# A change to a kernel

A Trainium2 kernel in raw Bass. Each change is traced through the code before it is run; then its result is given, and at the end why.

## The inputs

From the reference program:

~~~python
kernel_name = 'mk_adaln_ffn_d1_seqx_r8_f6dec9'
~~~

The reference program's inputs, by name, type and shape:

~~~text
x: float32 [128, 32, 256]
cond_1024: float32 [128, 128]
L0_cond_W3: float32 [128, 256]
L0_cond_b3: float32 [256]
L0_cond_W2: float32 [256, 256]
L0_cond_b2: float32 [256]
L0_ffn_gate_weight: float32 [64, 256]
L0_ffn_inv_mapping: int32 [8, 8]
L0_ffn_mask_up_W: float32 [8, 256, 8]
L0_ffn_gate_W: float32 [8, 176, 256]
L0_ffn_gate_qa: float32 [8, 8, 8, 256]
L0_ffn_gate_qb: float32 [8, 8, 176, 8]
L0_ffn_gate_scale: float32 [8, 176]
L0_ffn_up_W: float32 [8, 176, 256]
L0_ffn_up_qa: float32 [8, 8, 8, 256]
L0_ffn_up_qb: float32 [8, 8, 176, 8]
L0_ffn_up_scale: float32 [8, 176]
L0_ffn_down_W: float32 [8, 256, 176]
L0_ffn_down_qa: float32 [8, 8, 8, 176]
L0_ffn_down_qb: float32 [8, 8, 256, 8]
L0_ffn_down_scale: float32 [8, 256]
L0_ffn_sh_gate_W: float32 [352, 256]
L0_ffn_sh_up_W: float32 [352, 256]
L0_ffn_sh_down_W: float32 [256, 352]
~~~

## The kernel

This version passes the check below. Parts that the changes do not touch are left out, as marked.

~~~python
from contextlib import ExitStack, nullcontext
import concourse.bass as bass
from concourse import mybir
F32 = mybir.dt.float32
F32R = mybir.dt.float32r
I32 = mybir.dt.int32
ALU = mybir.AluOpType
ACT = mybir.ActivationFunctionType
AX = mybir.AxisListType.X
P = 128
BATCH, SEQ, H, COND = 128, 32, 256, 128
TOKENS = BATCH * SEQ
CH = 512
NCH = TOKENS // CH
CB = CH // SEQ
TT = CH // P
KH = H // P
E, F, K, R, TOPK = 64, 8, 8, 8, 6
KR = K * R
I = 176
TAIL = I - P
CW = KR + TAIL
ISH = 2 * I
SB = [(0, ISH - 2 * P), (ISH - 2 * P, P), (ISH - P, P)]
ROUTER = slice(P - E // 2, P)
assert SB[0][1] == ROUTER.start
XA, XGA, XC, XUB, XW = 0, P, 2 * P, 2 * P + CW, 3 * P + CW
QB = KH * XW
QGA, QGC, QUC, QUB = QB, QB + P, QB + P + CW, QB + P + 2 * CW
QW = 2 * P + 2 * CW
DN = QB + QW
SPLIT = DN + 2 * H
PIECES = NCH - 2
PW = -(-SPLIT // (2 * PIECES)) * 2
SPLITW = PW * PIECES
ADR = SPLITW
MU = ADR + 2 * KR
RAWW = MU + KH * P
SGW = 3 * 2 * P
BW2, BSG, BSD = 0, KH * H, KH * H + KH * SGW
BOOT = BSD + 3 * H
CONSTS = P + 3
NEG = -1.0e9
GONE = -3.0e38
ABSENT = 3.0e38
class Unit:
    def __init__(self, e, c, k, p, w):
        self.e, self.c, self.k, self.p, self.w = e, c, k, p, w
        self.now, self.last, self.same = k + 1, k + p, k
def steps(eng):
    def unit(i, t, j=0):
        return Unit(i * 2 + t // NCH, j * 2 + t % NCH, i * NCH + (j + t // 2), t % 2, (t // NCH) % 2)
    yield None, unit(0, 0), unit(0, 1), (0, None), None
    pairs = F // 2
    with eng.Fori(0, pairs) as i:
        for t0 in (0, NCH):
            with eng.Fori(0, (NCH - 2) // 2) as j:
                for t in (t0 + 1, t0 + 2):
                    yield unit(i, t - 1, j), unit(i, t, j), unit(i, t + 1, j), (t, j), i < pairs - 1
            for t in (t0 + NCH - 1, t0 + NCH):
                yield unit(i, t - 1), unit(i, t), unit(i, t + 1), (t, None), i < pairs - 1
def build(nc, xT, condT, W3, vecs, consts, inv, boot, raw_d, scale_d, outT):
    soft_d = nc.dram_tensor("soft_scratch", (NCH * (E + F), CH), F32, kind="Internal").ap()
    packed_d = nc.dram_tensor("packed_scratch", (NCH * 3 * E, CH), F32, kind="Internal").ap()
    with ExitStack() as ctx:
        def sb(name, cols, dt=F32):
            return ctx.enter_context(nc.sbuf_tensor(name, [P, cols], dt))
        def carve(arena, sizes):
            out, at = [], 0
            for n in sizes:
                out.append(arena[:, at:at + n])
                at += n
            assert at <= arena.shape[1], (at, arena.shape)
            return out
        y = sb("y", KH * TOKENS)[:, :].rearrange("p (k t) -> p k t", k=KH)
        hs = sb("h_split", 2 * KH * TOKENS, F32R)[:, :].rearrange("p (s k t) -> p s k t", s=2, k=KH)
# ... lines 77 to 87 left out
        b3s, b2s = vec[:, 0:KH], vec[:, KH:2 * KH]
        tail2 = sb("tail_hi_lo", CH, F32R)
        RA = sb("arena_r", 16 * CH + 2 * SPLITW, F32R)
        FA = sb("arena_f", 13 * CH)
        used = 2 * KH * CH + CH + 5 * TT * E + TT * (E + F) + TT * E + 2 * CH + TT * 8 + 2 * TT + 2 * TT * F + KH * CB
        LEFT = 13 * CH - used - CH
        (W2s, SGs, SDs, xcs, hSs, sfs) = carve(
            RA, [2 * KH * H, 2 * KH * SGW, 2 * 3 * H, 2 * KH * CH, 3 * 2 * CH, 2 * CH])
        W2s = W2s.rearrange("p (s k m) -> p s k m", s=2, k=KH)
        SGs = SGs.rearrange("p (s k m) -> p s k m", s=2, k=KH)
        SDs = SDs.rearrange("p (s b m) -> p s b m", s=2, b=3)
        xcs = xcs.rearrange("p (s k t) -> p s k t", s=2, k=KH)
# ... lines 100 to 104 left out
        xc = xc_.rearrange("p (k t) -> p k t", k=KH)
        hf = hf_.rearrange("p (k t) -> p k t", k=KH)
# ... lines 107 to 116 left out
        ap, sA, sC, mA, mC, adc, adp = f2[6:13]
        PS = ctx.enter_context(nc.psum_tensor("ps", [P, 8, CH], F32))
        pC, pA, pB, pG, pad, pa = (PS[:, n, :] for n in range(6))
        pY = PS[:, 6:8, :]
        APK = slice(P - 32, P - 32 + 3 * K)
        TAILS = slice(KR, CW)
        def sem(name):
            return ctx.enter_context(nc.semaphore(name))
        def sems(names):
            return [sem(n) for n in names.split()]
        def pairs(names):
            return [[sem(n + "_even"), sem(n + "_odd")] for n in names.split()]
        (q_in, consts_in, x_in, w2_in, sg_in, sd_in, raw_in, soft_out, y_out) = sems(
            "q_in consts_in x_in w2_in sg_in sd_in raw_in soft_out y_out")
        (inv_f, inv_n, inv_w, inv_c, onehot_ok, q_mm, q_ok, boot_hi, w2_lo, boot_lo) = sems(
            "inv_f inv_n inv_w inv_c onehot_ok q_mm q_ok boot_hi w2_lo boot_lo")
        (vsum_ok, xsum_ok, xc_ok, xc_hi, xc_lo, h_mm, hf_ok, h_hi, h_lo, rl_zero, rl_cp, tl_mm, lg_ok) = sems(
            "vsum_ok xsum_ok xc_ok xc_hi xc_lo h_mm hf_ok h_hi h_lo rl_zero rl_cp tl_mm lg_ok")
        (top_ok, absent_ok, rep_ok, dl_ok, ex_ok, sm_ok, rs_ok, wsel_ok, wn_ok, wT_mm, wT_cp, fl_mm) = sems(
            "top_ok absent_ok rep_ok dl_ok ex_ok sm_ok rs_ok wsel_ok wn_ok wT_mm wT_cp fl_mm")
        (z_neg, z_all, tot_ok, gm_ok, z_sub, z_exp, gs_ok, gr_ok, soft_ok, sT_mm, sT_cp, s_hi, s_lo) = sems(
            "z_neg z_all tot_ok gm_ok z_sub z_exp gs_ok gr_ok soft_ok sT_mm sT_cp s_hi s_lo")
        (sg_mm, s_sil, s_mul, s_ahi, s_alo, sy_mm, sy_add) = sems("sg_mm s_sil s_mul s_ahi s_alo sy_mm sy_add")
        a_mm, gA_mm, gB_mm, gC_mm, ad_mm, y_mm = pairs("a_mm gA_mm gB_mm gC_mm ad_mm y_mm")
        ap_ok, vg_lo, vu_lo, ad_sum, adp_ok, ad_lo, mulA, loA, mulC, loC, y_add = pairs(
            "ap_ok vg_lo vu_lo ad_sum adp_ok ad_lo mulA loA mulC loC y_add")
        vg_hi, vu_hi, xg_hi, xu_hi, ad_cp, silA, ad_hi, hiA, silC, hiC, thiC, tloC = pairs(
            "vg_hi vu_hi xg_hi xu_hi ad_cp silA ad_hi hiA silC hiC thiC tloC")
        scA, scC, wexp_in, wdn_in, scl_in, pk_in, pka_in = pairs("scA scC wexp_in wdn_in scl_in pk_in pka_in")
        (foldQ, foldR, piece_hi, piece_lo, adw_hi, adw_lo, g_mm, g_hi, a3_ok, g3g_ok, g3u_ok, zeros_ok) = sems(
            "foldQ foldR piece_hi piece_lo adw_hi adw_lo g_mm g_hi a3_ok g3g_ok g3u_ok zeros_ok")
        def f32(v):
            return v.bitcast(F32)
        def when(eng, t, steps_, cond):
            return eng.If(cond) if t in steps_ else nullcontext()
        def real(e):
            if isinstance(e, int):
                return e
            return nc.s_assert_within(e, 0, F - 1, skip_runtime_bounds_check_because="left out in the last pair")
        def chunks(eng, body):
            body(0, True, False)
            with eng.Fori(1, NCH - 1) as c:
                body(c, False, False)
            body(NCH - 1, False, True)
# ... lines 161 to 171 left out
            def load_split(e):
                e = real(e)
                sp.dma_start(raw[:, 0:SPLITW], raw_d[bass.ds(e * P, P), 0:SPLITW]).then_inc(raw_in, 16)
                row = scale_d[bass.ds(e, 1), :]
                sp.dma_start(scb[:, :], bass.AP(row.tensor, row.offset, [[0, P], [1, QW + H]])).then_inc(raw_in, 16)
            def load_rest(e):
                sp.dma_start(raw[:, ADR:RAWW], raw_d[bass.ds(real(e) * P, P), ADR:RAWW]).then_inc(raw_in, 16)
# ... lines 179 to 183 left out
            def store(c):
                sp.wait_ge(sT_cp, c + 1)
                sp.dma_start(soft_d[bass.ds(c * (E + F), E + F), :], sTs[0:E + F, :]).then_inc(soft_out, 16)
                sp.wait_ge(s_hi, c + 1)
                sp.dma_start(packed_d[bass.ds(c * 3 * E, E), :], f32(sfs[0:E, 0, :])).then_inc(soft_out, 16)
                sp.dma_start(packed_d[bass.ds(c * 3 * E + 2 * E, E), :], f32(sfs[0:E, 0, :])).then_inc(soft_out, 16)
                sp.wait_ge(s_lo, c + 1)
                sp.dma_start(packed_d[bass.ds(c * 3 * E + E, E), :], f32(sfs[0:E, 1, :])).then_inc(soft_out, 16)
            def next_split(e):
                sp.wait_ge(piece_hi, e * PIECES)
                sp.wait_ge(piece_lo, e * PIECES)
                sp.wait_ge(g_mm, e)
                load_split(e)
            def next_rest(e):
                sp.wait_ge(adw_hi, e)
                sp.wait_ge(adw_lo, e)
                load_rest(e)
# ... lines 201 to 253 left out
        def _(pe):
            def product(out, parts, first=True, last=True):
                for n, (lhsT, rhs) in enumerate(parts):
                    mm = pe.matmul(out, lhsT, rhs, start=first and n == 0, stop=last and n == len(parts) - 1)
                return mm
            def three(w_hi, w_lo, v_hi, v_lo):
                return [(w_hi, v_hi), (w_lo, v_hi), (w_hi, v_lo)]
            pe.wait_ge(q_in, 16 * 3)
            for m in range(KH):
                mm = product(PS[:, 2, m * BATCH:(m + 1) * BATCH], [(W3s[:, m * P:(m + 1) * P], cTs)])
            mm.then_inc(q_mm, 1)
            def h_products(c):
                pe.wait_ge(xc_hi, c + 1)
                pe.wait_ge(xc_lo, c + 1)
                pe.wait_ge(hf_ok, c)
                for m in range(KH):
                    ms = slice(m * P, (m + 1) * P)
                    mm = product(PS[:, m, :], [x for k in range(KH) for x in
                                               three(W2s[:, 0, k, ms], W2s[:, 1, k, ms], xcs[:, 0, k, :], xcs[:, 1, k, :])])
                mm.then_inc(h_mm, 1)
            def h_of(c):
                return [[hs[:, s, k, bass.ds(c * CH, CH)] for k in range(KH)] for s in (0, 1)]
            pe.wait_ge(boot_hi, 1)
            pe.wait_ge(w2_lo, 1)
            h_products(0)
            pe.wait_ge(consts_in, 16 * 2)
            pe.wait_ge(onehot_ok, 1)
            pe.wait_ge(boot_hi, 3)
            pe.wait_ge(boot_lo, 2)
            def shared_up(c, b):
                hh, hl = h_of(c)
                pe.wait_ge(s_mul, c * 3 + b)
                if b == 1:
                    pe.wait_ge(rl_cp, c + 1)
                for g in (0, 1):
                    ms = slice((2 * b + g) * P, (2 * b + g + 1) * P)
                    mm = product(PS[:, 4 + g, :], [x for k in range(KH) for x in
                                                     three(SGs[:, 0, k, ms], SGs[:, 1, k, ms], hh[k], hl[k])])
                mm.then_inc(sg_mm, 1)
            def shared_down(c, b):
                n = SB[b][1]
                pe.wait_ge(s_ahi, c * 3 + b + 1)
                pe.wait_ge(s_alo, c * 3 + b + 1)
                if b == 0:
                    pe.wait_ge(sy_add, c)
                for m in range(KH):
                    ms = slice(m * P, (m + 1) * P)
                    mm = product(PS[:, 6 + m, :], three(SDs[0:n, 0, b, ms], SDs[0:n, 1, b, ms],
                                                        hSs[0:n, b, 0, :], hSs[0:n, b, 1, :]),
                                 first=b == 0, last=b == 2)
                mm.then_inc(sy_mm, 1)
            def gather(c):
                pe.wait_ge(wT_cp, c + 1)
                for j in range(TT // 2):
                    mm = product(PS[:, 3, (TT // 2 + j) * P:(TT // 2 + j + 1) * P],
                                 [(wTs[:, j * P:(j + 1) * P], onehot[:, :])])
                mm.then_inc(fl_mm, 1)
            def groups_to_rows(c):
                pe.wait_ge(soft_ok, c + 1)
                pe.wait_ge(tot_ok, c + 1)
                pe.wait_ge(sT_cp, c)
                for j in range(TT):
                    mm = pe.transpose(PS[0:E + F, 2, j * P:(j + 1) * P], st[:, j, :], eye)
                mm.then_inc(sT_mm, 1)
            def g_products(e, bank):
                pe.wait_ge(raw_in, e * 48 + 48)
                pe.wait_ge(a3_ok, e)
                pe.wait_ge(g3g_ok, e)
                pe.wait_ge(g3u_ok, e)
                product(bank[:, 0:XW], [(raw[:, MU + k * P:MU + (k + 1) * P], raw[:, k * XW:(k + 1) * XW])
                                        for k in range(KH)]).then_inc(g_mm, 1)
            def phase1(c, first, last):
                pe.wait_ge(h_hi, c + 1)
                pe.wait_ge(h_lo, c + 1)
                shared_up(c, 0)
                if not first:
                    gather(c - 1)
                    shared_down(c - 1, 2)
                pe.wait_ge(rl_cp, c + 1)
                pe.wait_ge(tot_ok, c)
                pe.wait_ge(z_all, c)
                for j in range(TT):
                    mm = pe.transpose(PS[:, 3, j * P:(j + 1) * P], RLs[:, j * P:(j + 1) * P], eye)
                mm.then_inc(tl_mm, 1)
                shared_up(c, 1)
                if last:
                    pe.wait_ge(hf_ok, NCH)
                    g_products(0, pA)
                else:
                    h_products(c + 1)
                shared_up(c, 2)
                shared_down(c, 0)
                if not first and not last:
                    groups_to_rows(c - 1)
                shared_down(c, 1)
                if last:
                    groups_to_rows(c - 1)
                pe.wait_ge(wn_ok, c + 1)
                pe.wait_ge(lg_ok, c + 1)
                for j in range(TT // 2):
                    mm = pe.transpose(PS[:, 3, j * P:(j + 1) * P], wsel[:, 2 * j:2 * j + 2, :], eye)
                mm.then_inc(wT_mm, 1)
            chunks(pe, phase1)
            def w(n, s, at, width=P, rows=slice(0, P)):
                return Wt[n.w][rows, s, at:at + width]
            def from_h(n, at, width=P):
                hh, hl = h_of(n.c)
                return [x for k in range(KH) for x in
                        three(w(n, 0, k * XW + at, width), w(n, 1, k * XW + at, width), hh[k], hl[k])]
            def adapters_in(n, fresh):
                if fresh:
                    pe.wait_ge(piece_hi, n.e * PIECES + PIECES)
                    pe.wait_ge(piece_lo, n.e * PIECES + PIECES)
                    pe.wait_ge(a3_ok, n.e + 1)
                pe.wait_ge(ap_ok[1 - n.p], n.last)
                product(pa, from_h(n, XA), last=False)
                pe.wait_ge(pka_in[n.p], n.same * 16 + 16)
                product(pa, [(A3[APK, n.w, :], Xg[n.p][APK, :])], first=False).then_inc(a_mm[n.p], 1)
            def down_adapter(n, fresh):
                if fresh:
                    pe.wait_ge(adw_hi, n.e + 1)
                    pe.wait_ge(adw_lo, n.e + 1)
                pe.wait_ge(hiA[n.p], n.now)
                pe.wait_ge(loA[n.p], n.now)
                pe.wait_ge(thiC[n.p], n.now)
                pe.wait_ge(tloC[n.p], n.now)
                pe.wait_ge(ad_sum[1 - n.p], n.last)
                product(pad, [(ADt[0:CW, n.w, 1, :], tail2[0:CW, :]),
                              (ADt[:, n.w, 0, :], Ahi[n.p]), (ADt[:, n.w, 0, :], Alo[n.p])]).then_inc(ad_mm[n.p], 1)
# ... lines 383 to 448 left out
        def _(act):
            def copy(out, in_):
                return act.activation(out, in_, ACT.Copy)
            act.dma_start(cTs, condT).then_inc(q_in, 16)
            act.dma_start(vec[:, :], vecs).then_inc(q_in, 16)
            act.dma_start(cst[:, :], consts).then_inc(consts_in, 16)
            act.dma_start(invs, bass.AP(inv.tensor, 0, [[0, P], [1, E]])).then_inc(consts_in, 16)
            act.wait_ge(w2_in, 16)
            copy(W2s[:, 0].rearrange("p k m -> p (k m)"), raw[:, BW2:BSG]).then_inc(boot_hi, 1)
            def condition_high(c):
                act.wait_ge(xc_ok, c + 1)
                act.wait_ge(h_mm, c)
                copy(xcs[:, 0], xc).then_inc(xc_hi, 1)
            def h_high(c):
                act.wait_ge(h_mm, c + 1)
                act.wait_ge(h_hi, c)
                act.wait_ge(h_lo, c)
                for m in range(KH):
                    last = act.activation(hf[:, m, :], PS[:, m, :], ACT.Relu, bias=b2s[:, m:m + 1])
                last.then_inc(hf_ok, 1)
                act.wait_ge(hf_ok, c + 1)
                copy(hs[:, 0, :, bass.ds(c * CH, CH)], hf).then_inc(h_hi, 1)
            condition_high(0)
            act.wait_ge(sg_in, 16)
            copy(SGs[:, 0].rearrange("p k m -> p (k m)"), raw[:, BSG:BSD]).then_inc(boot_hi, 1)
            act.wait_ge(sd_in, 16)
            copy(SDs[:, 0].rearrange("p b m -> p (b m)"), SDraw).then_inc(boot_hi, 1)
            act.wait_ge(boot_hi, 3)
            act.wait_ge(boot_lo, 2)
            h_high(0)
            def shared_silu(c, b):
                n = SB[b][1]
                act.wait_ge(sg_mm, c * 3 + b + 1)
                act.wait_ge(s_mul, c * 3 + b)
                act.activation(sS[0:n, :], PS[0:n, 4, :], ACT.Silu).then_inc(s_sil, 1)
            def shared_high(c, b, first):
                n = SB[b][1]
                act.wait_ge(s_mul, c * 3 + b + 1)
                if not first:
                    act.wait_ge(sy_mm, c * 3 + b - 2)
                copy(hSs[0:n, b, 0, :], mS[0:n, :]).then_inc(s_ahi, 1)
            def routed_rows(c):
                act.wait_ge(wT_mm, c + 1)
                act.wait_ge(fl_mm, c)
                copy(wTs, PS[:, 3, 0:TT * E]).then_inc(wT_cp, 1)
            def groups_exp(c):
                act.wait_ge(z_sub, c + 1)
                act.activation(z, z, ACT.Exp).then_inc(z_exp, 1)
            def group_rows(c):
                act.wait_ge(sT_mm, c + 1)
                act.wait_ge(soft_out, c * 64)
                act.wait_ge(s_lo, c)
                copy(sTs[0:E + F, :], PS[0:E + F, 2, :]).then_inc(sT_cp, 1)
            def group_rows_high(c):
                act.wait_ge(sT_cp, c + 1)
                copy(sfs[0:E, 0, :], sTs[0:E, :]).then_inc(s_hi, 1)
            def g_high(e, bank=pG):
                act.wait_ge(g_mm, e + 1)
                act.wait_ge(a3_ok, e)
                act.wait_ge(g3g_ok, e)
                act.wait_ge(g3u_ok, e)
                copy(Gh[:, :], bank[:, 0:XW]).then_inc(g_hi, 1)
            def phase1(c, first, last):
                if not first:
                    routed_rows(c - 1)
                shared_silu(c, 0)
                act.wait_ge(tl_mm, c)
                act.wait_ge(rl_zero, 1)
                copy(RLs[0:E // 2, :], PS[ROUTER, 4, :])
                copy(RLs[E // 2:E, :], PS[ROUTER, 5, :]).then_inc(rl_cp, 1)
                if not last:
                    condition_high(c + 1)
                shared_high(c, 0, first)
                shared_silu(c, 1)
                if last:
                    g_high(0, pA)
                act.wait_ge(dl_ok, c + 1)
                act.activation(ex, ex, ACT.Exp).then_inc(ex_ok, 1)
                if not first:
                    groups_exp(c - 1)
                shared_high(c, 1, first)
                if not last:
                    h_high(c + 1)
                shared_silu(c, 2)
                if not first:
                    group_rows(c - 1)
                shared_high(c, 2, first)
                if not first:
                    group_rows_high(c - 1)
            chunks(act, phase1)
            routed_rows(NCH - 1)
            def adapters_high(n):
                g, u = slice(0, KR), slice(KR, P)
                act.wait_ge(ap_ok[n.p], n.now)
                act.wait_ge(gB_mm[n.p], n.same)
                copy(Vg[n.p][g, :], ap[g, :]).then_inc(vg_hi[n.p], 1)
                copy(Vu[n.p][u, :], ap[u, :]).then_inc(vu_hi[n.p], 1)
            def adapters_high_again(n):
                g, u = slice(0, KR), slice(KR, P)
                copy(Xg[n.p][g, :], ap[g, :]).then_inc(xg_hi[n.p], 1)
                copy(Xu[n.p][u, :], ap[u, :]).then_inc(xu_hi[n.p], 1)
            for prev, cur, nxt, (t, _j), more in steps(act):
                if prev is None:
                    act.wait_ge(sg_mm, 3 * NCH)
                    adapters_high(cur)
                    groups_exp(NCH - 1)
                    adapters_high_again(cur)
                    group_rows(NCH - 1)
                    group_rows_high(NCH - 1)
                else:
                    act.wait_ge(ad_mm[prev.p], prev.now)
                    act.wait_ge(ad_sum[1 - prev.p], prev.last)
                    copy(adc[0:KR, :], pad[KR:P, :]).then_inc(ad_cp[prev.p], 1)
                with when(act, t, (15, 16), more):
                    adapters_high(nxt)
                if prev is not None:
                    act.wait_ge(adp_ok[prev.p], prev.now)
                    act.wait_ge(y_mm[prev.p], prev.same)
                    copy(Rhi[prev.p][0:KR, :], adp[0:KR, :]).then_inc(ad_hi[prev.p], 1)
                if prev is None:
                    act.wait_ge(zeros_ok, 4)
                with when(act, t, (16,), more):
                    act.wait_ge(gC_mm[cur.p], cur.now)
                    act.wait_ge(mulC[1 - cur.p], cur.last)
                    act.activation(sC[TAILS, :], pC[0:TAIL, :], ACT.Silu).then_inc(silC[cur.p], 1)
                with when(act, t, (15, 16), more):
                    adapters_high_again(nxt)
                with when(act, t, (16,), more):
                    act.wait_ge(gA_mm[cur.p], cur.now)
                    act.wait_ge(mulA[1 - cur.p], cur.last)
                    act.activation(sA, pA, ACT.Silu).then_inc(silA[cur.p], 1)
                    act.wait_ge(mulC[cur.p], cur.now)
                    act.wait_ge(y_mm[cur.p], cur.same)
                    copy(Rhi[cur.p][TAILS, :], mC[TAILS, :]).then_inc(hiC[cur.p], 1)
                    act.wait_ge(ad_mm[1 - cur.p], cur.last)
                    copy(tail2[0:TAIL, :], mC[TAILS, :]).then_inc(thiC[cur.p], 1)
                    act.wait_ge(mulA[cur.p], cur.now)
                    copy(Ahi[cur.p], mA).then_inc(hiA[cur.p], 1)
                    act.wait_ge(loC[cur.p], cur.now)
                    copy(tail2[TAILS, :], f32(Rlo[cur.p][TAILS, :])).then_inc(tloC[cur.p], 1)
                if prev is None:
                    g_high(1)
                if t in (8, 16):
                    with act.If(more):
                        g_high(cur.e + 1)
        @block.vector
        def _(dve):
            sub = ALU.subtract
            def condition(c):
                xs = y[:, :, bass.ds(c * CH, CH)].rearrange("p k (b s) -> p k b s", s=SEQ)
                dve.wait_ge(x_in, c * 16 + 16)
                dve.wait_ge(xsum_ok, c)
                dve.tensor_reduce(vs.rearrange("p (k b) -> p k b", k=KH), xs, AX, ALU.add).then_inc(vsum_ok, 1)
                dve.wait_ge(vsum_ok, c + 1)
                dve.wait_ge(xc_hi, c)
                dve.wait_ge(xc_lo, c)
                for k in range(KH):
                    last = dve.scalar_tensor_tensor(
                        xc[:, k, :].rearrange("p (b s) -> p b s", s=SEQ), xs[:, k], float(SEQ),
                        vs[:, k * CB:(k + 1) * CB].unsqueeze(2).broadcast_to([P, CB, SEQ]), ALU.mult, ALU.add)
                last.then_inc(xsum_ok, 1)
            condition(0)
            dve.wait_ge(q_in, 16 * 3)
            dve.wait_ge(q_mm, 1)
            for m in range(KH):
                last = dve.tensor_scalar(q[:, m, :], PS[:, 2, m * BATCH:(m + 1) * BATCH], b3s[:, m:m + 1], 0.0,
                                         ALU.add, ALU.max)
            last.then_inc(q_ok, 1)
            dve.wait_ge(q_ok, 1)
            dve.wait_ge(xsum_ok, 1)
            for k in range(KH):
                v = xc[:, k, :].rearrange("p (b s) -> p b s", s=SEQ)
                last = dve.tensor_tensor(v, v, q[:, k, 0:CB].unsqueeze(2).broadcast_to([P, CB, SEQ]), ALU.mult)
            last.then_inc(xc_ok, 1)
            dve.wait_ge(boot_hi, 1)
            dve.tensor_tensor(W2s[:, 1].rearrange("p k m -> p (k m)"), raw[:, BW2:BSG],
                              f32(W2s[:, 0].rearrange("p k m -> p (k m)")), sub).then_inc(w2_lo, 1)
            dve.wait_ge(xc_hi, 1)
            dve.tensor_tensor(xcs[:, 1], xc, f32(xcs[:, 0]), sub).then_inc(xc_lo, 1)
            dve.wait_ge(consts_in, 16 * 2)
            dve.tensor_copy(invf, invs).then_inc(inv_f, 1)
            dve.wait_ge(inv_f, 1)
            dve.tensor_scalar(invn, invf, 0.0, float(E), ALU.is_lt, ALU.mult).then_inc(inv_n, 1)
            dve.wait_ge(inv_n, 1)
            dve.tensor_tensor(invf, invf, invn, ALU.add).then_inc(inv_w, 1)
            dve.wait_ge(inv_w, 1)
            dve.tensor_scalar(invf, invf, 0.0, float(E - 1), ALU.max, ALU.min).then_inc(inv_c, 1)
            dve.wait_ge(inv_c, 1)
            for n in (0, 1):
                last = dve.tensor_scalar(onehot[:, n * E:(n + 1) * E], invf, rowno[:, n:n + 1], None, ALU.is_equal)
            last.then_inc(onehot_ok, 1)
            dve.wait_ge(h_hi, 1)
            dve.tensor_tensor(hs[:, 1, :, 0:CH], hf, f32(hs[:, 0, :, 0:CH]), sub).then_inc(h_lo, 1)
            def shared_mul(c, b):
                n = SB[b][1]
                dve.wait_ge(s_sil, c * 3 + b + 1)
                dve.wait_ge(s_ahi, c * 3 + b)
                dve.wait_ge(s_alo, c * 3 + b)
                dve.tensor_tensor(mS[0:n, :], PS[0:n, 5, :], sS[0:n, :], ALU.mult).then_inc(s_mul, 1)
            def by_group(v):
                return v.rearrange("p j (f k) -> p (j f) k", k=K)
            def groups_masked(c):
                flat = PS[:, 3, TT * E:2 * TT * E].rearrange("p (j e) -> p j e", j=TT)
                dve.wait_ge(fl_mm, c + 1)
                dve.wait_ge(soft_ok, c)
                dve.tensor_scalar(z, flat, 0.0, NEG, ALU.is_equal, ALU.mult).then_inc(z_neg, 1)
                dve.wait_ge(sT_mm, c)
                dve.tensor_reduce(st[:, :, E:E + F], flat.rearrange("p j (f k) -> p j f k", k=K), AX, ALU.add
                                  ).then_inc(tot_ok, 1)
                dve.wait_ge(z_neg, c + 1)
                dve.tensor_tensor(z, z, flat, ALU.add).then_inc(z_all, 1)
            def groups_less_max(c):
                dve.wait_ge(z_all, c + 1)
                dve.tensor_reduce(gm, by_group(z), AX, ALU.max).then_inc(gm_ok, 1)
                dve.wait_ge(gm_ok, c + 1)
                dve.tensor_tensor(by_group(z), by_group(z), gm.unsqueeze(2).broadcast_to([P, TT * F, K]), sub
                                  ).then_inc(z_sub, 1)
            def groups_normalised(c):
                dve.wait_ge(z_exp, c + 1)
                dve.tensor_reduce(gs, by_group(z), AX, ALU.add).then_inc(gs_ok, 1)
                dve.wait_ge(gs_ok, c + 1)
                dve.reciprocal(gs, gs).then_inc(gr_ok, 1)
                dve.wait_ge(gr_ok, c + 1)
                dve.tensor_tensor(st[:, :, 0:E].rearrange("p j (f k) -> p j f k", k=K),
                                  z.rearrange("p j (f k) -> p j f k", k=K),
                                  gs.rearrange("p (j f) -> p j f", j=TT).unsqueeze(3).broadcast_to([P, TT, F, K]),
                                  ALU.mult).then_inc(soft_ok, 1)
            def shared_add(c):
                yc = y[:, :, bass.ds(c * CH, CH)]
                dve.wait_ge(sy_mm, c * 3 + 3)
                dve.tensor_tensor(yc, yc, pY, ALU.add).then_inc(sy_add, 1)
            def g_rows(rows, e, out, cols, ok, bank):
                dve.wait_ge(g_hi, e + 1)
                dve.scalar_tensor_tensor(out[rows, :], f32(Gh[rows, cols]), lomask[rows, :], bank[rows, cols],
                                         ALU.mult, ALU.add).then_inc(ok, 1)
            low, high = slice(0, 3 * K), slice(KR, KR + 3 * K)
            def g_adapters(e, wp, bank=pG):
                g_rows(APK, e, A3[:, wp, :], slice(XA, XA + P), a3_ok, bank)
            def g_gate_up(e, wp, bank=pG):
                dve.wait_ge(piece_lo, e * PIECES + PIECES)
                g_rows(high, e, Wt[wp][:, 1, QGA:QGA + P + CW], slice(XGA, XGA + P + CW), g3g_ok, bank)
                g_rows(low, e, Wt[wp][:, 1, QUB:QUB + P], slice(XUB, XUB + P), g3u_ok, bank)
            def phase1(c, first, last):
                if not last:
                    condition(c + 1)
                if not first:
                    groups_masked(c - 1)
                shared_mul(c, 0)
                dve.wait_ge(tl_mm, c + 1)
                dve.wait_ge(dl_ok, c)
                dve.wait_ge(rep_ok, c)
                dve.tensor_copy(lg, PS[:, 3, :].rearrange("p (j s) -> p j s", j=TT)[:, :, 0:E]).then_inc(lg_ok, 1)
                dve.wait_ge(lg_ok, c + 1)
                if not first:
                    groups_less_max(c - 1)
                for j in range(TT):
                    mx = dve.max(top[:, j, :], lg[:, j, :])
                mx.then_inc(top_ok, 1)
                dve.wait_ge(top_ok, c + 1)
                dve.memset(top[:, :, TOPK:8], ABSENT).then_inc(absent_ok, 1)
                dve.wait_ge(absent_ok, c + 1)
                dve.wait_ge(ex_ok, c)
                dve.wait_ge(wsel_ok, c)
                dve.tensor_tensor(ex, lg, top[:, :, 0:1].broadcast_to([P, TT, E]), sub).then_inc(dl_ok, 1)
                for j in range(TT):
                    mr = dve.match_replace(rep[:, j, :], top[:, j, :], lg[:, j, :], GONE)
                mr.then_inc(rep_ok, 1)
                shared_mul(c, 1)
                if not first:
                    shared_add(c - 1)
                dve.wait_ge(ex_ok, c + 1)
                dve.tensor_reduce(sm, ex, AX, ALU.add).then_inc(sm_ok, 1)
                dve.wait_ge(sm_ok, c + 1)
                dve.reciprocal(rs, sm).then_inc(rs_ok, 1)
                dve.wait_ge(rep_ok, c + 1)
                dve.wait_ge(wT_mm, c)
                dve.scalar_tensor_tensor(wsel, rep, GONE / 2, ex, ALU.is_le, ALU.mult).then_inc(wsel_ok, 1)
                dve.wait_ge(wsel_ok, c + 1)
                dve.wait_ge(rs_ok, c + 1)
                dve.tensor_tensor(wsel, wsel, rs.unsqueeze(2).broadcast_to([P, TT, E]), ALU.mult).then_inc(wn_ok, 1)
                if not first:
                    groups_normalised(c - 1)
                shared_mul(c, 2)
                if last:
                    g_adapters(0, 0, pA)
                    g_gate_up(0, 0, pA)
            chunks(dve, phase1)
            def adapters_weighted(n):
                dve.wait_ge(a_mm[n.p], n.now)
                dve.wait_ge(wexp_in[n.p], n.same * 16 + 16)
                dve.wait_ge(vg_hi[1 - n.p], n.last)
                dve.wait_ge(vu_hi[1 - n.p], n.last)
                dve.wait_ge(xg_hi[1 - n.p], n.last)
                dve.wait_ge(xu_hi[1 - n.p], n.last)
                dve.wait_ge(vg_lo[1 - n.p], n.last)
                dve.wait_ge(vu_lo[1 - n.p], n.last)
                dve.tensor_tensor(ap, pa, wexp[n.p], ALU.mult).then_inc(ap_ok[n.p], 1)
            def adapters_low(n):
                g, u = slice(0, KR), slice(KR, P)
                dve.wait_ge(gB_mm[n.p], n.same)
                dve.wait_ge(vg_hi[n.p], n.now)
                dve.tensor_tensor(Vg[n.p][u, :], ap[g, :], f32(Vg[n.p][g, :]), sub).then_inc(vg_lo[n.p], 1)
                dve.wait_ge(vu_hi[n.p], n.now)
                dve.tensor_tensor(Vu[n.p][g, :], ap[u, :], f32(Vu[n.p][u, :]), sub).then_inc(vu_lo[n.p], 1)
            def add_y(n):
                yc = y[:, :, bass.ds(n.c * CH, CH)]
                dve.wait_ge(y_mm[n.p], n.now)
                dve.wait_ge(y_add[1 - n.p], n.last)
                dve.tensor_tensor(yc, yc, pY, ALU.add).then_inc(y_add[n.p], 1)
            for prev, cur, nxt, (t, _j), more in steps(dve):
# ... lines 759 to 790 left out
                with when(dve, t, (16,), more):
# ... lines 792 to 804 left out
                    dve.wait_ge(loA[1 - n.p], n.last)
                    dve.tensor_tensor(mA, pB, sA, ALU.mult).then_inc(mulA[n.p], 1)
                    dve.wait_ge(hiA[n.p], n.now)
                    dve.tensor_tensor(Alo[n.p], mA, f32(Ahi[n.p]), sub).then_inc(loA[n.p], 1)
                if prev is not None:
                    add_y(prev)
# ... lines 811 to 815 left out
                        g_adapters(cur.e + 1, 1 - cur.w)
        @block.gpsimd
        def _(pool):
            sub = ALU.subtract
            pool.memset(RLs, 0.0).then_inc(rl_zero, 1)
            def condition(c):
                for k in range(KH):
                    pool.wait_ge(q_ok, 1)
                    pool.wait_ge(xsum_ok, c + 1)
                    v = xc[:, k, :].rearrange("p (b s) -> p b s", s=SEQ)
                    qc = q[:, k, bass.ds(c * CB, CB)].unsqueeze(2).broadcast_to([P, CB, SEQ])
                    last = pool.tensor_tensor(v, v, qc, ALU.mult)
                last.then_inc(xc_ok, 1)
                pool.wait_ge(xc_hi, c + 1)
                pool.tensor_tensor(xcs[:, 1], xc, f32(xcs[:, 0]), sub).then_inc(xc_lo, 1)
            def h_low(c):
                pool.wait_ge(h_hi, c + 1)
                cols = bass.ds(c * CH, CH)
                pool.tensor_tensor(hs[:, 1, :, cols], hf, f32(hs[:, 0, :, cols]), sub).then_inc(h_lo, 1)
            def fold(e):
                pool.wait_ge(raw_in, e * 48 + 48)
                pool.tensor_tensor(raw[:, QB:QB + QW], raw[:, QB:QB + QW], scb[:, 0:QW], ALU.mult).then_inc(foldQ, 1)
                r = raw[0:KR, DN + H:DN + 2 * H]
                pool.tensor_tensor(r, r, scb[0:KR, QW:QW + H], ALU.mult).then_inc(foldR, 1)
            def piece(e, wp, z, before):
                cols = bass.ds(z * PW, PW)
                pool.wait_ge(foldQ, e + 1)
                pool.wait_ge(foldR, e + 1)
                if before is not None:
                    pool.wait_ge(y_mm[1], before)
                pool.tensor_copy(Wt[wp][:, 0, cols], raw[:, cols]).then_inc(piece_hi, 1)
                pool.wait_ge(piece_hi, e * PIECES + z + 1)
                pool.tensor_tensor(Wt[wp][:, 1, cols], raw[:, cols], f32(Wt[wp][:, 0, cols]), sub).then_inc(piece_lo, 1)
            def adapter_weights(e, wp):
                src = raw[:, ADR:MU].rearrange("p (k m) -> p k m", k=2)
                pool.tensor_copy(ADt[:, wp, :, 0:KR], src).then_inc(adw_hi, 1)
                pool.wait_ge(adw_hi, e + 1)
                pool.tensor_tensor(ADt[:, wp, :, KR:P], src, f32(ADt[:, wp, :, 0:KR]), sub).then_inc(adw_lo, 1)
# ... lines 854 to 859 left out
            def shared_low(c, b):
                n = SB[b][1]
                pool.wait_ge(s_ahi, c * 3 + b + 1)
                pool.tensor_tensor(hSs[0:n, b, 1, :], mS[0:n, :], f32(hSs[0:n, b, 0, :]), sub).then_inc(s_alo, 1)
            def group_rows_low(c):
                pool.wait_ge(s_hi, c + 1)
                pool.wait_ge(soft_out, c * 64)
                pool.tensor_tensor(sfs[0:E, 1, :], sTs[0:E, :], f32(sfs[0:E, 0, :]), sub).then_inc(s_lo, 1)
            def phase1(c, first, last):
                if last:
                    adapter_weights(0, 0)
                else:
                    condition(c + 1)
                shared_low(c, 0)
                if not first and not last:
                    piece(0, 0, c - 1, None)
                shared_low(c, 1)
                if not last:
                    h_low(c + 1)
                else:
                    pool.wait_ge(sg_mm, 3 * NCH)
                    for p in (0, 1):
                        pool.memset(f32(Xu[p][0:KR, :]), 0.0).then_inc(zeros_ok, 1)
                shared_low(c, 2)
                if first:
                    fold(0)
                else:
                    group_rows_low(c - 1)
            chunks(pool, phase1)
            pool.memset(f32(tail2[:, :]), 0.0).then_inc(zeros_ok, 1)
            pool.wait_ge(sT_mm, NCH)
            pool.wait_ge(fl_mm, NCH)
            pool.memset(sC, 0.0).then_inc(zeros_ok, 1)
            pool.wait_ge(zeros_ok, 4)
            group_rows_low(NCH - 1)
            for prev, cur, nxt, (t, j), more in steps(pool):
                with when(pool, t, (16,), more):
                    pool.wait_ge(scl_in[cur.p], cur.same * 16 + 16)
                    pool.wait_ge(silC[cur.p], cur.now)
                    pool.tensor_tensor(sC, sC, scl[cur.p], ALU.mult).then_inc(scC[cur.p], 1)
                    pool.wait_ge(silA[cur.p], cur.now)
                    pool.tensor_tensor(sA, sA, scl[cur.p], ALU.mult).then_inc(scA[cur.p], 1)
                if t == 0:
                    fold(1)
                    pool.wait_ge(soft_out, 64 * NCH)
                if t in (8, 16):
                    with pool.If(more):
# ... lines 907 to 915 left out
def kernel(x, cond_1024, L0_cond_W3, L0_cond_b3, L0_cond_W2, L0_cond_b2, L0_ffn_gate_weight, L0_ffn_inv_mapping,
# ... lines 917 to 923 left out
    def tiles(a):
        return a.reshape(-1, P, a.shape[-1]).transpose(1, 0, 2)
    def T(a):
        return np.swapaxes(np.asarray(a), -1, -2)
    def rk(a):
        return np.asarray(a).transpose(0, 3, 1, 2).reshape(F, KR, a.shape[2])
# ... lines 930 to 994 left out
    args = [nc.dram_tensor(n, a.shape, mybir.dt.from_np(a.dtype), kind="ExternalInput").ap() for n, a in arrays.items()]
    out = nc.dram_tensor("out_T", (P, KH, TOKENS), F32, kind="ExternalOutput").ap()
# ... lines 997 to 1000 left out
~~~

## The check

Each version is built for the chip and then run in the instruction-level simulator with its race detector on. The run must end, and the outputs must be finite and agree with the reference within bounds. A version can fail by a data race, a semaphore race, a deadlock, NaN or inf, wrong values, a read of memory that it has not written, or a refusal by the build. The simulator fills memory that was never written with NaN and refuses most reads of bytes that still belong to an earlier tile. The race detector takes semaphore waits and drains, with what follows from them, as order. Queue order serves between TensorE's matmuls and transposes, except in the row-tile case below; on another engine it does not order a compute instruction's write after an earlier compute instruction's read, whatever the distance. It also counts as data races, when nothing orders them, two engines on one PSUM bank and 32-partition quadrant, reads included; two matmuls from different row tiles of one tiling mode into one bank and quadrant; and two Pool instructions in which different Q7 cores both read or both write the same 16 partitions, the cores being counted from each operand's start partition. A wait on an engine's compute instruction covers its earlier compute instructions. Most reads of SBUF or PSUM bytes last written under another tensor's name are refused, padding included.

## Change 1, to the kernel above

~~~diff
--- before.py
+++ after.py
@@ -128,10 +128,10 @@
             return [[sem(n + "_even"), sem(n + "_odd")] for n in names.split()]
         (q_in, consts_in, x_in, w2_in, sg_in, sd_in, raw_in, soft_out, y_out) = sems(
             "q_in consts_in x_in w2_in sg_in sd_in raw_in soft_out y_out")
-        (inv_f, inv_n, inv_w, inv_c, onehot_ok, q_mm, q_ok, boot_hi, w2_lo, boot_lo) = sems(
-            "inv_f inv_n inv_w inv_c onehot_ok q_mm q_ok boot_hi w2_lo boot_lo")
-        (vsum_ok, xsum_ok, xc_ok, xc_hi, xc_lo, h_mm, hf_ok, h_hi, h_lo, rl_zero, rl_cp, tl_mm, lg_ok) = sems(
-            "vsum_ok xsum_ok xc_ok xc_hi xc_lo h_mm hf_ok h_hi h_lo rl_zero rl_cp tl_mm lg_ok")
+        (inv_f, inv_n, inv_w, inv_c, onehot_ok, q_mm, q_ok, boot_hi, w2_lo, boot_lo, xc_hi0, h_hi0, hf0_ok) = sems(
+            "inv_f inv_n inv_w inv_c onehot_ok q_mm q_ok boot_hi w2_lo boot_lo xc_hi0 h_hi0 hf0_ok")
+        (vsum_ok, xsum_ok, xc0_ok, xc_ok, xc_hi, xc_lo, h_mm, hf_ok, h_hi, h_lo, rl_zero, rl_cp, tl_mm, lg_ok) = sems(
+            "vsum_ok xsum_ok xc0_ok xc_ok xc_hi xc_lo h_mm hf_ok h_hi h_lo rl_zero rl_cp tl_mm lg_ok")
         (top_ok, absent_ok, rep_ok, dl_ok, ex_ok, sm_ok, rs_ok, wsel_ok, wn_ok, wT_mm, wT_cp, fl_mm) = sems(
             "top_ok absent_ok rep_ok dl_ok ex_ok sm_ok rs_ok wsel_ok wn_ok wT_mm wT_cp fl_mm")
         (z_neg, z_all, tot_ok, gm_ok, z_sub, z_exp, gs_ok, gr_ok, soft_ok, sT_mm, sT_cp, s_hi, s_lo) = sems(
@@ -268,9 +268,8 @@
                 pe.wait_ge(hf_ok, c)
                 for m in range(KH):
                     ms = slice(m * P, (m + 1) * P)
-                    mm = product(PS[:, m, :], [x for k in range(KH) for x in
-                                               three(W2s[:, 0, k, ms], W2s[:, 1, k, ms], xcs[:, 0, k, :], xcs[:, 1, k, :])])
-                mm.then_inc(h_mm, 1)
+                    product(PS[:, m, :], [x for k in range(KH) for x in
+                                               three(W2s[:, 0, k, ms], W2s[:, 1, k, ms], xcs[:, 0, k, :], xcs[:, 1, k, :])]).then_inc(h_mm, 1)
             def h_of(c):
                 return [[hs[:, s, k, bass.ds(c * CH, CH)] for k in range(KH)] for s in (0, 1)]
             pe.wait_ge(boot_hi, 1)
@@ -456,26 +455,35 @@
             act.wait_ge(w2_in, 16)
             copy(W2s[:, 0].rearrange("p k m -> p (k m)"), raw[:, BW2:BSG]).then_inc(boot_hi, 1)
             def condition_high(c):
+                act.wait_ge(xc0_ok, c + 1)
                 act.wait_ge(xc_ok, c + 1)
-                act.wait_ge(h_mm, c)
+                act.wait_ge(h_mm, c * KH)
                 copy(xcs[:, 0], xc).then_inc(xc_hi, 1)
             def h_high(c):
-                act.wait_ge(h_mm, c + 1)
                 act.wait_ge(h_hi, c)
                 act.wait_ge(h_lo, c)
                 for m in range(KH):
+                    act.wait_ge(h_mm, c * KH + m + 1)
                     last = act.activation(hf[:, m, :], PS[:, m, :], ACT.Relu, bias=b2s[:, m:m + 1])
                 last.then_inc(hf_ok, 1)
                 act.wait_ge(hf_ok, c + 1)
                 copy(hs[:, 0, :, bass.ds(c * CH, CH)], hf).then_inc(h_hi, 1)
-            condition_high(0)
+            act.wait_ge(xc0_ok, 1)
+            copy(xcs[:, 0, 0], xc[:, 0]).then_inc(xc_hi0, 1)
+            act.wait_ge(xc_ok, 1)
+            copy(xcs[:, 0, 1], xc[:, 1]).then_inc(xc_hi, 1)
             act.wait_ge(sg_in, 16)
             copy(SGs[:, 0].rearrange("p k m -> p (k m)"), raw[:, BSG:BSD]).then_inc(boot_hi, 1)
             act.wait_ge(sd_in, 16)
             copy(SDs[:, 0].rearrange("p b m -> p (b m)"), SDraw).then_inc(boot_hi, 1)
             act.wait_ge(boot_hi, 3)
             act.wait_ge(boot_lo, 2)
-            h_high(0)
+            for m in range(KH):
+                act.wait_ge(h_mm, m + 1)
+                act.activation(hf[:, m, :], PS[:, m, :], ACT.Relu, bias=b2s[:, m:m + 1]).then_inc(hf0_ok, 1)
+                act.wait_ge(hf0_ok, m + 1)
+                copy(hs[:, 0, m, 0:CH], hf[:, m, :]).then_inc((h_hi0, h_hi)[m], 1)
+            act.wait_ge(hf0_ok, KH)
             def shared_silu(c, b):
                 n = SB[b][1]
                 act.wait_ge(sg_mm, c * 3 + b + 1)
@@ -511,11 +519,12 @@
             def phase1(c, first, last):
                 if not first:
                     routed_rows(c - 1)
-                shared_silu(c, 0)
+                act.wait_ge(sg_mm, c * 3 + 1)
                 act.wait_ge(tl_mm, c)
                 act.wait_ge(rl_zero, 1)
                 copy(RLs[0:E // 2, :], PS[ROUTER, 4, :])
                 copy(RLs[E // 2:E, :], PS[ROUTER, 5, :]).then_inc(rl_cp, 1)
+                shared_silu(c, 0)
                 if not last:
                     condition_high(c + 1)
                 shared_high(c, 0, first)
@@ -547,30 +556,32 @@
                 g, u = slice(0, KR), slice(KR, P)
                 copy(Xg[n.p][g, :], ap[g, :]).then_inc(xg_hi[n.p], 1)
                 copy(Xu[n.p][u, :], ap[u, :]).then_inc(xu_hi[n.p], 1)
+            def tail_silu(n):
+                act.wait_ge(gC_mm[n.p], n.now)
+                act.wait_ge(mulC[1 - n.p], n.last)
+                act.activation(sC[TAILS, :], pC[0:TAIL, :], ACT.Silu).then_inc(silC[n.p], 1)
             for prev, cur, nxt, (t, _j), more in steps(act):
                 if prev is None:
                     act.wait_ge(sg_mm, 3 * NCH)
                     adapters_high(cur)
                     groups_exp(NCH - 1)
                     adapters_high_again(cur)
+                    act.wait_ge(zeros_ok, 4)
+                    tail_silu(cur)
                     group_rows(NCH - 1)
                     group_rows_high(NCH - 1)
+                    adapters_high(nxt)
                 else:
                     act.wait_ge(ad_mm[prev.p], prev.now)
                     act.wait_ge(ad_sum[1 - prev.p], prev.last)
                     copy(adc[0:KR, :], pad[KR:P, :]).then_inc(ad_cp[prev.p], 1)
-                with when(act, t, (15, 16), more):
-                    adapters_high(nxt)
-                if prev is not None:
+                    with when(act, t, (15, 16), more):
+                        adapters_high(nxt)
                     act.wait_ge(adp_ok[prev.p], prev.now)
                     act.wait_ge(y_mm[prev.p], prev.same)
                     copy(Rhi[prev.p][0:KR, :], adp[0:KR, :]).then_inc(ad_hi[prev.p], 1)
-                if prev is None:
-                    act.wait_ge(zeros_ok, 4)
-                with when(act, t, (16,), more):
-                    act.wait_ge(gC_mm[cur.p], cur.now)
-                    act.wait_ge(mulC[1 - cur.p], cur.last)
-                    act.activation(sC[TAILS, :], pC[0:TAIL, :], ACT.Silu).then_inc(silC[cur.p], 1)
+                    with when(act, t, (16,), more):
+                        tail_silu(cur)
                 with when(act, t, (15, 16), more):
                     adapters_high_again(nxt)
                 with when(act, t, (16,), more):
@@ -594,37 +605,44 @@
         @block.vector
         def _(dve):
             sub = ALU.subtract
-            def condition(c):
+            def condition_sums(c):
                 xs = y[:, :, bass.ds(c * CH, CH)].rearrange("p k (b s) -> p k b s", s=SEQ)
                 dve.wait_ge(x_in, c * 16 + 16)
                 dve.wait_ge(xsum_ok, c)
                 dve.tensor_reduce(vs.rearrange("p (k b) -> p k b", k=KH), xs, AX, ALU.add).then_inc(vsum_ok, 1)
+            def condition_xsum(c):
+                xs = y[:, :, bass.ds(c * CH, CH)].rearrange("p k (b s) -> p k b s", s=SEQ)
                 dve.wait_ge(vsum_ok, c + 1)
                 dve.wait_ge(xc_hi, c)
                 dve.wait_ge(xc_lo, c)
-                for k in range(KH):
+                for k in reversed(range(KH)):
                     last = dve.scalar_tensor_tensor(
                         xc[:, k, :].rearrange("p (b s) -> p b s", s=SEQ), xs[:, k], float(SEQ),
                         vs[:, k * CB:(k + 1) * CB].unsqueeze(2).broadcast_to([P, CB, SEQ]), ALU.mult, ALU.add)
                 last.then_inc(xsum_ok, 1)
-            condition(0)
+            def condition_q(c, k, ok):
+                dve.wait_ge(xsum_ok, c + 1)
+                dve.wait_ge(q_ok, 1)
+                v = xc[:, k, :].rearrange("p (b s) -> p b s", s=SEQ)
+                qc = q[:, k, bass.ds(c * CB, CB)].unsqueeze(2).broadcast_to([P, CB, SEQ])
+                dve.tensor_tensor(v, v, qc, ALU.mult).then_inc(ok, 1)
+            condition_sums(0)
+            condition_xsum(0)
             dve.wait_ge(q_in, 16 * 3)
             dve.wait_ge(q_mm, 1)
             for m in range(KH):
                 last = dve.tensor_scalar(q[:, m, :], PS[:, 2, m * BATCH:(m + 1) * BATCH], b3s[:, m:m + 1], 0.0,
                                          ALU.add, ALU.max)
             last.then_inc(q_ok, 1)
-            dve.wait_ge(q_ok, 1)
-            dve.wait_ge(xsum_ok, 1)
-            for k in range(KH):
-                v = xc[:, k, :].rearrange("p (b s) -> p b s", s=SEQ)
-                last = dve.tensor_tensor(v, v, q[:, k, 0:CB].unsqueeze(2).broadcast_to([P, CB, SEQ]), ALU.mult)
-            last.then_inc(xc_ok, 1)
+            condition_q(0, 0, xc0_ok)
+            condition_q(0, 1, xc_ok)
             dve.wait_ge(boot_hi, 1)
             dve.tensor_tensor(W2s[:, 1].rearrange("p k m -> p (k m)"), raw[:, BW2:BSG],
                               f32(W2s[:, 0].rearrange("p k m -> p (k m)")), sub).then_inc(w2_lo, 1)
+            dve.wait_ge(xc_hi0, 1)
+            dve.tensor_tensor(xcs[:, 1, 0], xc[:, 0], f32(xcs[:, 0, 0]), sub)
             dve.wait_ge(xc_hi, 1)
-            dve.tensor_tensor(xcs[:, 1], xc, f32(xcs[:, 0]), sub).then_inc(xc_lo, 1)
+            dve.tensor_tensor(xcs[:, 1, 1], xc[:, 1], f32(xcs[:, 0, 1]), sub).then_inc(xc_lo, 1)
             dve.wait_ge(consts_in, 16 * 2)
             dve.tensor_copy(invf, invs).then_inc(inv_f, 1)
             dve.wait_ge(inv_f, 1)
@@ -637,8 +655,10 @@
             for n in (0, 1):
                 last = dve.tensor_scalar(onehot[:, n * E:(n + 1) * E], invf, rowno[:, n:n + 1], None, ALU.is_equal)
             last.then_inc(onehot_ok, 1)
+            dve.wait_ge(h_hi0, 1)
+            dve.tensor_tensor(hs[:, 1, 0, 0:CH], hf[:, 0], f32(hs[:, 0, 0, 0:CH]), sub)
             dve.wait_ge(h_hi, 1)
-            dve.tensor_tensor(hs[:, 1, :, 0:CH], hf, f32(hs[:, 0, :, 0:CH]), sub).then_inc(h_lo, 1)
+            dve.tensor_tensor(hs[:, 1, 1, 0:CH], hf[:, 1], f32(hs[:, 0, 1, 0:CH]), sub).then_inc(h_lo, 1)
             def shared_mul(c, b):
                 n = SB[b][1]
                 dve.wait_ge(s_sil, c * 3 + b + 1)
@@ -690,7 +710,12 @@
                 g_rows(low, e, Wt[wp][:, 1, QUB:QUB + P], slice(XUB, XUB + P), g3u_ok, bank)
             def phase1(c, first, last):
                 if not last:
-                    condition(c + 1)
+                    condition_sums(c + 1)
+                if not first:
+                    shared_mul(c - 1, 2)
+                if not last:
+                    condition_xsum(c + 1)
+                    condition_q(c + 1, 0, xc0_ok)
                 if not first:
                     groups_masked(c - 1)
                 shared_mul(c, 0)
@@ -728,8 +753,8 @@
                 dve.tensor_tensor(wsel, wsel, rs.unsqueeze(2).broadcast_to([P, TT, E]), ALU.mult).then_inc(wn_ok, 1)
                 if not first:
                     groups_normalised(c - 1)
-                shared_mul(c, 2)
                 if last:
+                    shared_mul(c, 2)
                     g_adapters(0, 0, pA)
                     g_gate_up(0, 0, pA)
             chunks(dve, phase1)
@@ -819,13 +844,11 @@
             sub = ALU.subtract
             pool.memset(RLs, 0.0).then_inc(rl_zero, 1)
             def condition(c):
-                for k in range(KH):
-                    pool.wait_ge(q_ok, 1)
-                    pool.wait_ge(xsum_ok, c + 1)
-                    v = xc[:, k, :].rearrange("p (b s) -> p b s", s=SEQ)
-                    qc = q[:, k, bass.ds(c * CB, CB)].unsqueeze(2).broadcast_to([P, CB, SEQ])
-                    last = pool.tensor_tensor(v, v, qc, ALU.mult)
-                last.then_inc(xc_ok, 1)
+                pool.wait_ge(q_ok, 1)
+                pool.wait_ge(xsum_ok, c + 1)
+                v = xc[:, 1, :].rearrange("p (b s) -> p b s", s=SEQ)
+                qc = q[:, 1, bass.ds(c * CB, CB)].unsqueeze(2).broadcast_to([P, CB, SEQ])
+                pool.tensor_tensor(v, v, qc, ALU.mult).then_inc(xc_ok, 1)
                 pool.wait_ge(xc_hi, c + 1)
                 pool.tensor_tensor(xcs[:, 1], xc, f32(xcs[:, 0]), sub).then_inc(xc_lo, 1)
             def h_low(c):
@@ -891,12 +914,13 @@
             pool.wait_ge(fl_mm, NCH)
             pool.memset(sC, 0.0).then_inc(zeros_ok, 1)
             pool.wait_ge(zeros_ok, 4)
-            group_rows_low(NCH - 1)
             for prev, cur, nxt, (t, j), more in steps(pool):
                 with when(pool, t, (16,), more):
                     pool.wait_ge(scl_in[cur.p], cur.same * 16 + 16)
                     pool.wait_ge(silC[cur.p], cur.now)
                     pool.tensor_tensor(sC, sC, scl[cur.p], ALU.mult).then_inc(scC[cur.p], 1)
+                    if prev is None:
+                        group_rows_low(NCH - 1)
                     pool.wait_ge(silA[cur.p], cur.now)
                     pool.tensor_tensor(sA, sA, scl[cur.p], ALU.mult).then_inc(scA[cur.p], 1)
                 if t == 0:
~~~

### Trace

1. Hunks in order.
 - Semaphores `xc_hi0`, `h_hi0`, `hf0_ok`, `xc0_ok` are created.
 - `h_products` increments `h_mm` once per m (banks 0 and 1), two per chunk.
 - ACT `condition_high` and `h_high` take the new `h_mm` counts. The boot copies of `xcs` are split by k. The call `h_high(0)` becomes an inline loop on `hf`, `hs`, `hf0_ok`, `h_hi0`, `h_hi`.
 - ACT phase1: the `RLs` copies (banks 4 and 5) come before `shared_silu(c, 0)`.
 - ACT steps: `tail_silu`, with the `t == 0` work made explicit.
 - DVE: `condition` splits into `condition_sums`, `condition_xsum`, `condition_q`; the low parts of `xcs` and `hs` for chunk 0 are split by k.
 - DVE phase1: `shared_mul(c - 1, 2)` moves into the next trip.
 - Pool: `condition` multiplies k=1 only; `group_rows_low(NCH - 1)` moves into the step loop.

2. Semaphore total. The printed lists come to 76 single names and 36 pairs, so 148 before and 152 after. The Trainium skill's overview gives 256 per core, so these lists alone do not exhaust them.

3. Boot of `xc`. `condition_xsum(0)` writes k=1 and then k=0, and `xsum_ok` becomes 1 on the later one. `condition_q(0, 0, xc0_ok)` and `condition_q(0, 1, xc_ok)` both wait on `xsum_ok` 1 and `q_ok` 1. ACT waits on each semaphore before its half copy. Could DVE read `xcs[:, 0, 0]` too soon? `dve.wait_ge(xc_hi0, 1)` closes that. The first low half carries no increment, but the second gives `xc_lo` 1, and a wait on it covers the earlier DVE instruction. PE's `xc_hi` 1 covers both ACT copies likewise.

4. `h_mm` counts. Chunk 0 produces 1 and 2, chunk 1 produces 3 and 4, chunk 7 produces 15 and 16. `condition_high(1)` waits for `1 * KH` = 2, so PE has finished reading the old `xcs`. `h_high(1)` waits for 3 and then 4, `h_high(7)` for 15 and then 16. At boot ACT may read bank 0 after `h_mm` 1 while PE still writes bank 1. Those are different banks, and the skill's PSUM page puts a collision within one bank and quadrant only.

5. Boot of `hf`. The m=0 trip waits for `h_mm` 1, writes `hf[:, 0]`, takes `hf0_ok` to 1, copies to `hs` and increments `h_hi0`. The m=1 trip does the same with `h_mm` 2 and `hf0_ok` 2, and increments `h_hi` to 1. DVE reads half 0 after `h_hi0` and half 1 after `h_hi`; ACT's write of `hf[:, 1]` is disjoint from DVE's read of `hf[:, 0]`. The data of chunk 0 is sound.

6. The removed block also carried an increment: `h_high(0)` ran `last.then_inc(hf_ok, 1)`. Does anything else now take `hf_ok` to 1 before chunk 1? The inline loop increments `hf0_ok`, `h_hi0` and `h_hi`. The following line `act.wait_ge(hf0_ok, KH)` is a wait and increments nothing. The only remaining printed increment of `hf_ok` is inside `h_high(c)`, now called for c = 1 to 7.

7. Who waits on `hf_ok`? `h_products(c)` has `pe.wait_ge(hf_ok, c)`, which is 0 for the boot call and passes. In `phase1(0, True, False)` PE runs `shared_up(0, 0)`, the transposes and `shared_up(0, 1)`, then calls `h_products(1)`, which needs `hf_ok` 1.

8. Can ACT supply that 1? In phase1(0) ACT reaches `h_high(1)`. Its `h_hi` 1 and `h_lo` 1 are met, then m=0 needs `act.wait_ge(h_mm, 3)`. `h_mm` stands at 2. The third increment belongs to the first product of `h_products(1)`, behind PE's wait on `hf_ok` 1. ACT's increment of `hf_ok` comes after its wait for `h_mm` 3. Each engine waits on the other.

9. Could the cycle be avoided if that PE wait were met? `h_high(1)` itself would raise `hf_ok` from 0 to 1 and then execute `act.wait_ge(hf_ok, c + 1)`, which is 2. ACT would stop there as well. The last trip's `pe.wait_ge(hf_ok, NCH)` wants 8 where only seven increments remain. All three counts still assume the chunk 0 increment.

10. Is some earlier wait or race met first? ACT's `RLs` copies need `sg_mm` 1, `tl_mm` 0 and `rl_zero` 1, all available. `shared_silu(0, 0)` follows, then DVE multiplies from bank 5 after `s_sil`, which covers ACT's reads of banks 4 and 5. PE's `shared_up(0, 1)` needs `s_mul` 1 and `rl_cp` 1, both reached. No stop comes before `h_products(1)`.

11. Chunk 1's condition, which does run. DVE's `condition_xsum(1)` waits for `xc_hi` 1 and `xc_lo` 1. DVE then takes k=0 and Pool k=1, disjoint halves, both after `xsum_ok` 2. ACT waits for `xc0_ok` 2 and `xc_ok` 2 before copying. Pool's low part follows `xc_hi` 2, which carries DVE's k=0 write. `xc_ok` goes 1 by DVE and 2 by Pool; Pool's follows `xsum_ok` 2, later on DVE than the first increment, so no increments compete.

12. The moved `shared_mul(c - 1, 2)`. For c=1 it waits for `s_sil` 3, `s_ahi` 2 and `s_alo` 2. PE's `shared_up(1, 0)` wants `s_mul` 3, which DVE gives after only `condition_sums(2)`, itself needing `xsum_ok` 2. This order makes no cycle, though the run would not get so far.

13. The `tail_silu` and `group_rows_low` moves lie in the step loop after phase 1. The gate and up products behind `gC_mm` are partly left out, so nothing is claimed on them; the stop comes earlier.

14. Weighing. The missing `hf_ok` increment for chunk 0 holds on every schedule, because PE and ACT form a closed cycle in the first phase1 trip. The accesses that run before it are ordered by the lines quoted. The forecast is a hang, with PE on `hf_ok` 1 and ACT on `h_mm` 3.

Verdict before the run: it deadlocks (chance of passing: 2 in 100).

### Result

The version deadlocked.

~~~text
DeadlockException: Deadlock detected!
simulate(): machine quiescent with 47 timeline(s) still parked — deadlock:
  core 0 I-2023: parked on SemWait { wait: SyncWait { sync_type: semaphore, id: 128, ant_name: Some("h_mm"), wait_mode: sem_ge_imm, wait_value: Some(3), wait_reg: None }, receive_overhead_ns: 8 }
  core 0 I-2658: parked on SemWait { wait: SyncWait { sync_type: semaphore, id: 162, ant_name: Some("s_sil"), wait_mode: sem_ge_reg, wait_value: None, wait_reg: Some("DVE_tmp_2654") }, receive_overhead_ns: 11 }
  core 0 I-3439: parked on SemWait { wait: SyncWait { sync_type: semaphore, id: 130, ant_name: Some("h_hi"), wait_mode: sem_ge_imm, wait_value: Some(2), wait_reg: None }, receive_overhead_ns: 35 }
  core 0 I-3897: parked on SemWait { wait: SyncWait { sync_type: semaphore, id: 158, ant_name: Some("sT_cp"), wait_mode: sem_ge_reg, wait_value: None, wait_reg: Some("SP_tmp_85") }, receive_overhead_ns: 0 }
[cut]
~~~

## Trying a fix

Steps 6 to 9 found this fault: I-2023, parked on `h_mm` 3, is the wait of `h_high(1)`. Its cut message omits PE's `hf_ok` 1. The repair can count chunk 0 in `hf_ok` once, after both Relus; the second Relu supplies that.

~~~diff
--- before.py
+++ after.py
@@ -481,8 +481,7 @@
             for m in range(KH):
                 act.wait_ge(h_mm, m + 1)
-                act.activation(hf[:, m, :], PS[:, m, :], ACT.Relu, bias=b2s[:, m:m + 1]).then_inc(hf0_ok, 1)
-                act.wait_ge(hf0_ok, m + 1)
+                act.activation(hf[:, m, :], PS[:, m, :], ACT.Relu, bias=b2s[:, m:m + 1]).then_inc((hf0_ok, hf_ok)[m], 1)
+                act.wait_ge((hf0_ok, hf_ok)[m], 1)
                 copy(hs[:, 0, m, 0:CH], hf[:, m, :]).then_inc((h_hi0, h_hi)[m], 1)
-            act.wait_ge(hf0_ok, KH)
             def shared_silu(c, b):
                 n = SB[b][1]
~~~

The second Relu takes `hf_ok` to 1, and its completion covers the first, so `h_products(1)` may overwrite banks 0 and 1. `hf_ok` then reaches 8 by chunk 7. `hf0_ok` now ends at 1, so the wait for `KH` goes. The main risk is later: Pool now delays `group_rows_low(NCH - 1)` behind `scl_in` and `silC`, and the order of SP's loads and PE's gate products is left out. The printed waits of phase 1 close no other cycle. Chance of passing: 85 in 100.

The patched version passed the check.

The run confirms that `hf_ok` again counts chunk 0 and that the run now ends; the patched version was not run on a chip. The patch cures the fault, adds no order and keeps the split by k, giving up only the redundant wait for `KH`. The worry over `group_rows_low(NCH - 1)` rested on left-out lines; the pass shows no stop there, but no run tested that move alone.

## Why change 1 failed

The rule comes from the code: a wait for n needs increments that add up to n and do not depend on that wait; here each adds one. Before the change, `h_high(0)` ended its Relu loop with `last.then_inc(hf_ok, 1)`, so each chunk gave one count, chunk 0 included, before PE asked for it. A chip would hang too, since its sequencers wait on the same unmet values; it was not run there.

The trace in hindsight. The forecast was right. Steps 6 to 8 decided it, and the message prints the ACT wait they foresaw. It also supports step 10, as ACT got as far as `h_high(1)`. DVE's wait on `s_sil` with a register value fits the looped trip of step 12, stopped at the first wait of the moved `shared_mul(c - 1, 2)`; that this order makes no cycle is borne out by the later pass, not by this message. The patched version leaves the moves of steps 11 to 13 unchanged, so its pass shows that the check accepts them together. Step 13 left the products behind `gC_mm` open because of left-out lines.

To carry over. When a first call of a counted helper is unrolled inline with new semaphores, list every increment the helper made and check that each wait elsewhere that counts chunk 0, here `hf_ok` with `c`, `c + 1` and `NCH`, still gets it, or has its count lowered where other waits already give the order.
